# A change to a kernel

A Trainium2 kernel in raw Bass. Each change is traced through the code before it is run; then its result is given, and at the end why.

## The inputs

From the reference program:

~~~python
kernel_name = 'mk_sandwich_d1_jaxref_r8_49f40a'
~~~

The reference program's inputs, by name, type and shape:

~~~text
L0_attn_x: float32 [8, 512, 128]
L0_attn_w_qkv: float32 [128, 6144]
L0_attn_w_out: float32 [1024, 128]
L0_ffn_router_W: float32 [128, 15]
L0_ffn_router_b: float32 [15]
L0_ffn_sW1: float32 [128, 128]
L0_ffn_sb1: float32 [128]
L0_ffn_sW2: float32 [128, 128]
L0_ffn_sb2: float32 [128]
L0_ffn_eW1: float32 [15, 128, 128]
L0_ffn_eb1: float32 [15, 128]
L0_ffn_eW2: float32 [15, 128, 128]
L0_ffn_eb2: float32 [15, 128]
~~~

## The kernel

This version passes the check below. Parts that the changes do not touch are left out, as marked.

~~~python
import concourse.bass as bass
from concourse import mybir
from contextlib import ExitStack
P = 128
B, S, D = 8, 512, 128
H = 8
NT = S // P
E = 15
EA = E + 1
TOPK = 3
SCALE = float(D) ** -0.5
EPS = 1e-5
MASKED = -1e30
BIG = 3e38
F32 = mybir.dt.float32
F32R = mybir.dt.float32r
FFN_HEAD = 4
LOOP_HEAD = 6
P_GROUPS = [3], [2], [1, 0]
ROWS = [3, 2, 1, 0]
QKVS = dict(qu=0, ku=1, vu=2, q=3, k=4, v=5)
def castle_moe(nc, x, w_qkv, w_out, router_w, router_b, s_w1, s_b1, s_w2, s_b2, e_w1, e_b1, e_w2, e_b2, out):
    ALU, ACT, AX = mybir.AluOpType, mybir.ActivationFunctionType, mybir.AxisListType
    ctx = ExitStack()
    with ctx:
        def sb(name, shape, dt=F32):
            return ctx.enter_context(nc.sbuf_tensor(name, shape, dt))
        def sem(name):
            return ctx.enter_context(nc.semaphore(name))
# ... lines 30 to 41 left out
        SILU_ROW = (NT - 1) * P
        SILU_SIZE = (NT - 1) * S + P
# ... lines 44 to 66 left out
        half_power = sb("half_power", [P, NT])
        x_in, x_res = sb("x_in", [P, NT, D]), sb("x_res", [P, NT, D])
        xn = sb("xn", [P, NT, D])
        xn_t, xn_hi, xn_lo = sb("xn_t", [P, S]), sb("xn_hi", [P, S], F32R), sb("xn_lo", [P, S], F32R)
# ... lines 71 to 75 left out
        x1n = sb("x1n", [P, NT, D])
        y_t, y_hi, y_lo = sb("y_t", [P, S]), sb("y_hi", [P, S], F32R), sb("y_lo", [P, S], F32R)
        top, route_sum, route_inv = sb("top", [P, NT]), sb("route_sum", [P, NT]), sb("route_inv", [P, NT])
        logits, gates = sb("logits", [P, NT, E]), sb("gates", [P, NT, E])
        above, ties, rank = sb("above", [P, NT, E]), sb("ties", [P, NT, E]), sb("rank", [P, NT, E])
        tied, top8, n_above = sb("tied", [P, NT, E, E]), sb("top8", [P, NT, 8]), sb("n_above", [P, NT])
        cw, cw_t = sb("cw", [P, NT, EA]), sb("cw_t", [EA, S])
        bank = [ctx.enter_context(nc.psum_tensor(f"bank{n}", [P, 512], F32)) for n in range(8)]
        b_att, b_q, b_u, b_la = bank[0], bank[1], bank[2], bank[3]
        b_rows, b_pt = bank[4:6], bank[6:8]
        VALUES_V = [1, 3, 8, 9, 10, 11, 12, 13]
        VALUES_A = [0, 2, 4, 5, 6, 7, 14, 15]
        VALUE_BANK = [5, 4, 7, 5, 4, 7, 5, 4, 7, 0, 1, 4, 5, 7, 6, 0]
        YE_BANK = [bank[6], bank[7], bank[3], bank[1]]
        CW_BEFORE, BIAS_BEFORE = 3, 5
        b_cw = bank[2]
        def value_bank(k):
            return bank[VALUE_BANK[k]]
        names = """w_loaded x_loaded ffn_loaded res_loaded consts_made stored
            wt_made wt_moved_a wt_moved_v prod_made prod_hi prod_lo wu_hi_made w1_hi_made w1_lo_made splits_made silu_zeroed b1_made b1_moved
            xn_ready xt_made xt_moved xhi_made xlo_made x1_ready val_made val_hi val_moved_a val_moved_v
            q_made u_made qhi_made qlo_made u_moved quku_made tanh_la la_made su_made tanh_made silu_made silu_masked
            row_made row_maxed row_exped inv_made row_normed pt_made pt_hi pt_moved att_made att_moved atok_made
            stats_made mv_made var_ready rstd_ready x1n_ready normed_made yt_made yt_moved yhi_made ylo_made
            logits_made logits_moved logits_shifted gates_exped route_step ties_ready ties_masked cw_ready cwt_made cwt_moved bias_made bias_added
            hid_made hid_ready ye_made ye_added result_ready""".split()
        s = {n: sem(n) for n in names}
        for n in QKVS:
            s["w_" + n] = sem("w_" + n)
        def p_blocks(dst, src, rows):
            at = 0
            for i in rows:
                n = min(i + 1, NT - 1)
                yield (dst[:, i * P:i * P + 9 * P].rearrange("p (j q) -> p j q", j=3)[:, 0:n, 0:P] if i <= 1 else
                       dst[:, P:10 * P].rearrange("p (j q) -> p j q", j=3)[:, 0:n, (i - 1) * P:i * P],
                       src[:, at:at + n * P].rearrange("p (j q) -> p j q", q=P))
                at += (i + 1) * P
        def p_bank(h, n):
            return (b_pt[0], b_pt[1], b_u if h == H - 1 else b_q)[n]
        def normalise(dst, tiles, which=range(NT)):
            for t in which:
                last = nc.vector.tensor_scalar(dst[:, t, :], tiles[t], mv[:, t, 0:1], rstd[:, t:t + 1], ALU.subtract, ALU.mult)
            return last
        x_tiles = [x_in[:, t, :] for t in range(NT)]
        att_tiles = [b_pt[0][:, t * P:(t + 1) * P] for t in range(NT)]
        x1_tiles = [x1[:, t, :] for t in range(NT)]
        ffn_tiles = [ffn[:, t, :] for t in range(NT)]
        block = ctx.enter_context(nc.Block())
        xv = x.rearrange("b (t p) d -> b p t d", p=P)
        ov = out.rearrange("b (t p) d -> b p t d", p=P)
        order = ["qu", "ku", "q", "k", "v"]
        PRODUCT_BANK = [4, 5, 6, 7, 2, 3]
        products = [("mu", 0, 1), ("mq", 2, 3), ("wv", 4, None)]
        prod_dst = dict(mu=(mu_hi, mu_lo), mq=(mq_hi, mq_lo), wv=(wv_hi, wv_lo))
        @block.sync
        def _(sp):
            sp.dma_start(x_in[:, :, :], xv[0]).then_inc(s["x_loaded"], 16)
            for n in order[0:2] + ["vu"] + order[2:]:
                sp.dma_start(w_raw[n], w_qkv[:, QKVS[n] * 1024:(QKVS[n] + 1) * 1024]).then_inc(s["w_" + n], 16)
            sp.dma_start(wo_raw[:, :, :], w_out.rearrange("(h p) n -> p h n", p=P)).then_inc(s["w_loaded"], 16)
            sp.dma_start(w1_raw[:, 0:E, :], e_w1.rearrange("e d n -> d e n")).then_inc(s["ffn_loaded"], 16)
            sp.dma_start(w1_raw[:, E, :], s_w1).then_inc(s["ffn_loaded"], 16)
            sp.dma_start(w2[:, 0:E, :], e_w2.rearrange("e d n -> d e n")).then_inc(s["ffn_loaded"], 16)
            sp.dma_start(w2[:, E, :], s_w2).then_inc(s["ffn_loaded"], 16)
            sp.dma_start(b1_raw[0:E, :], e_b1).then_inc(s["ffn_loaded"], 16)
            sp.dma_start(b1_raw[E:EA, :], s_b1.rearrange("(a n) -> a n", a=1)).then_inc(s["ffn_loaded"], 16)
            sp.dma_start(b2[0:E, :], e_b2).then_inc(s["ffn_loaded"], 16)
            sp.dma_start(b2[E:EA, :], s_b2.rearrange("(a n) -> a n", a=1)).then_inc(s["ffn_loaded"], 16)
            sp.dma_start(rw[:, :], router_w).then_inc(s["ffn_loaded"], 16)
            sp.dma_start(rb[:, :], router_b.partition_broadcast(P)).then_inc(s["stored"], 16)
            def load_x(b):
                sp.wait_ge(s["xn_ready"], b)
                sp.dma_start(x_in[:, :, :], xv[b]).then_inc(s["x_loaded"], 16)
            def load_residual(b):
                sp.wait_ge(s["x1_ready"], b)
                sp.dma_start(x_res[:, :, :], xv[b]).then_inc(s["res_loaded"], 16)
            def store(b):
                sp.wait_ge(s["result_ready"], b + 1)
                sp.dma_start(ov[b], result[:, :, :]).then_inc(s["stored"], 16)
            load_x(1)
            sp.dma_start(x_res[:, :, :], xv[0]).then_inc(s["res_loaded"], 16)
            with sp.Fori(0, B - 2) as b:
                load_x(b + 2)
                load_residual(b + 1)
                store(b)
            load_residual(B - 1)
            store(B - 2)
            store(B - 1)
            sp.wait_ge(s["stored"], 16 * (B + 1))
        @block.gpsimd
        def _(pool):
# ... lines 167 to 182 left out
            def inv_sqrt(n):
                pool.wait_ge(s["var_ready"], n)
                g.tensor_tensor(rstd[:, :], var_eps[:, :], half_power[:, :], ALU.pow).then_inc(s["rstd_ready"], 1)
            def whole(dst, hi, lo):
                return g.tensor_tensor(dst, hi.bitcast(F32), lo.bitcast(F32), ALU.add)
            def whole_x(n):
                pool.wait_ge(s["xlo_made"], n)
                whole(xn_t[:, :], xn_hi[:, :], xn_lo[:, :]).then_inc(s["xt_moved"], 1)
            def whole_y(b):
                pool.wait_ge(s["ylo_made"], b + 1)
                whole(y_t[:, :], y_hi[:, :], y_lo[:, :]).then_inc(s["yt_moved"], 1)
            def finish(b):
                pool.wait_ge(s["stored"], 16 * b + 16)
                pool.wait_ge(s["normed_made"], 2 * b + 2)
                g.tensor_tensor(result[:, :, :], normed[:, :, :], x1[:, :, :], ALU.add).then_inc(s["result_ready"], 1)
            def add_attention(b):
                pool.wait_ge(s["res_loaded"], 16 * b + 16)
                pool.wait_ge(s["normed_made"], 2 * b + 1)
                g.tensor_tensor(x1[:, :, :], normed[:, :, :], x_res[:, :, :], ALU.add).then_inc(s["x1_ready"], 1)
            def mask_silu(h):
                pool.reg_add(silu_count, silu_count, 1)
                pool.wait_ge(s["consts_made"], 8)
                pool.wait_ge(s["silu_made"], silu_count)
                g.affine_select(out=diag[h % 2], in_=diag[h % 2], compare_op=ALU.is_ge, fill=MASKED, base=0,
                                pattern=[[0, NT], [-1, P]], channel_multiplier=1).then_inc(s["silu_masked"], 1)
            def head(b, h, masks=True, norm=None, routing=None):
                for n, i in enumerate(ROWS):
                    if n == 2 and routing is not None:
                        mask_ties(routing)
                    pool.reg_add(row_count, row_count, 1)
                    pool.wait_ge(s["consts_made"], 8)
                    pool.wait_ge(s["inv_made"], row_count)
                    g.tensor_scalar(probs[i], probs[i], row_inv[:, i:i + 1], 1.0,
                                    ALU.mult, ALU.mult).then_inc(s["row_normed"], 1)
                if norm is not None:
                    inv_sqrt(norm)
                if masks:
                    mask_silu(h + 1)
            def mask_ties(b):
                pool.wait_ge(s["ties_ready"], b + 1)
                pairs = [P, NT, E, E]
                g.tensor_tensor(tied[:, :, :, :], ties[:, :, :].unsqueeze(2).to_broadcast(pairs),
                                lower[:, :, :].unsqueeze(1).to_broadcast(pairs), ALU.mult).then_inc(s["ties_masked"], 1)
# ... lines 226 to 258 left out
        def _(pe):
            mm = nc.tensor.matmul
            def mm3(dst, a_hi, a_lo, c_hi, c_lo, start=True, stop=True, skip=False):
                mm(dst, a_lo, c_hi, start=start, stop=False, skip_group_check=skip)
                mm(dst, a_hi, c_lo, start=False, stop=False, skip_group_check=skip)
                return mm(dst, a_hi, c_hi, start=False, stop=stop, skip_group_check=skip)
            def tile(t):
                return slice(t * P, (t + 1) * P)
            def transpose_x():
                for t in range(NT):
                    last = nc.tensor.transpose(b_q[:, tile(t)], xn[:, t, :], ident[:, :])
                last.then_inc(s["xt_made"], 1)
            def value_group(k, b):
                before = [n for n in range(k) if VALUE_BANK[n] == VALUE_BANK[k]]
                if before:
                    wait_values(before[-1], b)
                elif VALUE_BANK[k] == 1:
                    pe.wait_ge(s["qlo_made"], H * b + 1)
                if k == 14:
                    pe.wait_ge(s["b1_moved"], 1)
                    if not isinstance(b, int):
                        pe.wait_ge(s["normed_made"], 2 * b - 1)
                hi, lo = ((wu_hi, wu_lo), (wv_hi, wv_lo))[k // 8]
                t, half = (k % 8) // 2, k % 2
                c = slice(half * 512, half * 512 + 512)
                mm3(value_bank(k)[:, :], xn_hi[:, tile(t)], xn_lo[:, tile(t)], hi[:, c], lo[:, c])\
                    .then_inc(s["val_made"], 1)
            def wait_values(k, b):
                if k in VALUES_V:
                    pe.wait_ge(s["val_moved_v"], len(VALUES_V) * b + VALUES_V.index(k) + 1)
                else:
                    pe.wait_ge(s["val_moved_a"], len(VALUES_A) * b + VALUES_A.index(k) + 1)
            def project_u(h):
                c = slice(h * D, (h + 1) * D)
                mm3(b_u[:, :], mu_hi[:, c], mu_lo[:, c], xn_hi[:, :], xn_lo[:, :]).then_inc(s["u_made"], 1)
            def project_q(h):
                c = slice(h * D, (h + 1) * D)
                mm3(b_q[:, :], mq_hi[:, c], mq_lo[:, c], xn_hi[:, :], xn_lo[:, :]).then_inc(s["q_made"], 1)
            def lookahead_logits(g1, first_of=None):
                pe.wait_ge(s["u_moved"], g1)
                if first_of is not None:
                    pe.wait_ge(s["xt_moved"], first_of + 1)
                if not isinstance(g1, int) or g1 > 1:
                    pe.wait_ge(s["silu_made"], g1 - 1)
                for t in range(NT):
                    last = mm(b_la[:, tile(t)], xn_t[:, tile(t)], qu_t[:, tile(t)], start=True, stop=True)
                last.then_inc(s["quku_made"], 1)
            def lookahead_sum(h, g1):
                pe.wait_ge(s["la_made"], g1)
                for t in range(NT):
                    last = mm(b_la[:, tile(t)], la_t[:, t, :], vu[:, t, h * D:(h + 1) * D], start=True, stop=True)
                last.then_inc(s["su_made"], 1)
            def score_row(n):
                i = ROWS[n]
                w = (i + 1) * P
                mm3(b_rows[n % 2][:, 0:w], q_hi[:, tile(i)], q_lo[:, tile(i)], xn_hi[:, 0:w], xn_lo[:, 0:w])\
                    .then_inc(s["row_made"], 1)
            def transpose_rows(rows, dst, signal=True):
                at = 0
                for i in rows:
                    for j in range(i + 1):
                        last = nc.tensor.transpose(dst[:, at:at + P], probs[i][:, tile(j)], ident[:, :])
                        at += P
                last.then_inc(s["pt_made"], 1)
            def attend(h, j):
                c = slice(h * D, (h + 1) * D)
                first, end = h == 0 and j == 0, h == H - 1 and j == NT - 1
                if j == NT - 1:
                    return mm(b_att[:, j * P:S], vp_last[:, c], p_last[h % 2], start=first, stop=end, skip_group_check=True)
                at = slice(4 * j * P, (3 * j + NT) * P)
                return mm3(b_att[:, j * P:S], vp_hi[:, j, c], vp_lo[:, j, c], p_hi[h % 2][:, at], p_lo[h % 2][:, at],
                           start=first, stop=end, skip=True)
            def hidden_layer(e):
                mm3(b_rows[e % 2][:, :], w1_hi[:, e, :], w1_lo[:, e, :], y_hi[:, :], y_lo[:, :]).then_inc(s["hid_made"], 1)
            def output_layer(b, e):
                pe.wait_ge(s["hid_ready"], EA * b + e + 1)
                if e < 4 and not isinstance(b, int):
                    if e == 2:
                        pe.wait_ge(s["silu_made"], H * b + H + FFN_HEAD + 1)
                    else:
                        pe.wait_ge(s["pt_moved"], 3 * (H * b + H + FFN_HEAD) - {0: 2, 1: 1, 3: 0}[e])
                if e >= 4:
                    pe.wait_ge(s["ye_added"], EA * b + e - 3)
                for t in range(NT):
                    last = mm(YE_BANK[e % 4][:, tile(t)], hidden[e % 2][:, tile(t)], w2[:, e, :], start=True, stop=True)
                last.then_inc(s["ye_made"], 1)
            pe.wait_ge(s["consts_made"], 8)
            for k in range(10):
                m, half = k // 2, k % 2
                if half == 0:
                    pe.wait_ge(s["w_" + order[m]], 16)
                if k >= 4:
                    pe.wait_ge(s["wt_moved_a" if k % 2 == 0 else "wt_moved_v"], (k - 4) // 2 + 1)
                for n in range(4):
                    c = (half * 4 + n) * D
                    last = nc.tensor.transpose(bank[4 + k % 4][:, tile(n)], w_raw[order[m]][:, c:c + D], ident[:, :])
                last.then_inc(s["wt_made"], 1)
                if k == 3:
                    pe.wait_ge(s["xn_ready"], 1)
                    transpose_x()
            pe.wait_ge(s["wt_moved_a"], 5)
            pe.wait_ge(s["wt_moved_v"], 5)
            pe.wait_ge(s["w_loaded"], 16)
            k = 0
            for name, left, right in products:
                for half in range(2):
                    for n in range(4):
                        h = half * 4 + n
                        rhs = wo_raw[:, h, :] if right is None else w_t[:, right, h * D:(h + 1) * D]
                        last = mm(bank[PRODUCT_BANK[k]][:, tile(n)], w_t[:, left, h * D:(h + 1) * D], rhs, start=True, stop=True)
                    last.then_inc(s["prod_made"], 1)
                    k += 1
            def head(b, h, finishing=None, finished=None):
                g0 = H * b + h
                pe.wait_ge(s["qlo_made"], g0 + 1)
                if h == 0:
                    wait_values(11, b)
                score_row(0)
                if h == 0:
                    wait_values(12, b)
                score_row(1)
                if finished is not None and h == FFN_HEAD:
                    pe.wait_ge(s["ye_added"], EA * finished + EA - 1)
                if h < H - 1:
                    lookahead_logits(g0 + 2)
                if h >= 2:
                    pe.wait_ge(s["pt_moved"], 3 * g0 - 1)
                    attend(h - 1, 2)
                    attend(h - 1, 3)
                if finishing is not None and h == 2:
                    router_logits(finishing)
                pe.wait_ge(s["row_maxed"], 4 * g0 + 1)
                score_row(2)
                pe.wait_ge(s["row_maxed"], 4 * g0 + 2)
                score_row(3)
                if h == 0:
                    value_group(14, b)
                    value_group(15, b)
                if h == 1:
                    wait_values(15, b)
                if h:
                    pe.wait_ge(s["pt_moved"], 3 * g0)
                    attend(h - 1, 0)
                if h == H - 1 and not isinstance(b, int):
                    pe.wait_ge(s["xn_ready"], b + 2)
                    transpose_x()
                if finishing is not None and h == 1:
                    transpose_x1n(finishing, b_u)
                if h < H - 1:
                    lookahead_sum(h + 1, g0 + 2)
                    project_q(h + 1)
                if finishing is not None and h == 2:
                    pe.wait_ge(s["logits_moved"], finishing + 1)
                pe.wait_ge(s["row_normed"], 4 * g0 + 1)
                if h == 0:
                    wait_values(14, b)
                transpose_rows(P_GROUPS[0], b_pt[0])
                if h:
                    attend(h - 1, 1)
                pe.wait_ge(s["row_normed"], 4 * g0 + 2)
                if h == 0:
                    wait_values(13, b)
                transpose_rows(P_GROUPS[1], b_pt[1])
                if h < H - 2 and not (finishing is not None and h == 1):
                    project_u(h + 2)
                if h == 1:
                    attend(h - 1, 2)
                    attend(h - 1, 3)
                if finishing is not None and h == 1:
                    pe.wait_ge(s["ylo_made"], finishing + 1)
                    project_u(h + 2)
                if h < H - 1:
                    pe.wait_ge(s["qlo_made"], g0 + 2)
                pe.wait_ge(s["row_normed"], 4 * g0 + 4)
                transpose_rows(P_GROUPS[2], p_bank(h, 2))
            def transpose_x1n(b, dst):
                pe.wait_ge(s["x1n_ready"], b + 1)
                for t in range(NT):
                    last = nc.tensor.transpose(dst[:, tile(t)], x1n[:, t, :], ident[:, :])
                last.then_inc(s["yt_made"], 1)
            def router_logits(b):
                pe.wait_ge(s["yt_moved"], b + 1)
                for t in range(NT):
                    c = slice(t * 16, t * 16 + E)
                    last = mm(b_u[:, c], y_t[:, tile(t)], rw[:, :], start=True, stop=True)
                last.then_inc(s["logits_made"], 1)
            def transpose_gates(b):
                pe.wait_ge(s["cw_ready"], b + 1)
                if not isinstance(b, int):
                    pe.wait_ge(s["u_moved"], H * b + H + FFN_HEAD + 2)
                for t in range(NT):
                    last = nc.tensor.transpose(b_cw[0:EA, tile(t)], cw[:, t, :], ident[:, :])
                last.then_inc(s["cwt_made"], 1)
            def gated_biases(b):
                pe.wait_ge(s["cwt_moved"], b + 1)
                for t in range(NT):
                    last = mm(b_cw[:, tile(t)], cw_t[:, tile(t)], b2[:, :], start=True, stop=True)
                last.then_inc(s["bias_made"], 1)
            def experts(b):
                pe.wait_ge(s["w1_lo_made"], 2)
                pe.wait_ge(s["b1_moved"], 1)
                hidden_layer(0)
                hidden_layer(1)
                for e in range(EA):
                    if e == CW_BEFORE:
                        transpose_gates(b)
                    if e == BIAS_BEFORE:
                        gated_biases(b)
                    output_layer(b, e)
                    if e + 2 < EA:
                        hidden_layer(e + 2)
            def attend_last(b):
                pe.wait_ge(s["pt_moved"], 3 * (H * b + H))
                for j in range(NT):
                    last = attend(H - 1, j)
                last.then_inc(s["att_made"], 1)
            def attention_tokens(b):
                pe.wait_ge(s["att_moved"], b + 1)
                for t in range(NT):
                    last = nc.tensor.transpose(b_pt[0][:, tile(t)], att_t[:, tile(t)], ident[:, :])
                last.then_inc(s["atok_made"], 1)
            pe.wait_ge(s["prod_lo"], 6)
            pe.wait_ge(s["xlo_made"], 1)
            pe.wait_ge(s["splits_made"], 1)
            for k in range(8):
                value_group(k, 0)
            project_u(0)
            project_q(0)
            lookahead_logits(1, first_of=0)
            for k in range(8, 12):
                value_group(k, 0)
            wait_values(3, 0)
            wait_values(7, 0)
            lookahead_sum(0, 1)
            project_u(1)
            for k in range(12, 14):
                value_group(k, 0)
            pe.wait_ge(s["ffn_loaded"], 16 * 9)
            nc.tensor.transpose(b_pt[0][:, 0:EA], b1_raw[:, :], ident[0:EA, 0:EA]).then_inc(s["b1_made"], 1)
            for h in range(LOOP_HEAD):
                head(0, h)
            with pe.Fori(0, B - 1) as b:
                for h in range(LOOP_HEAD, H):
                    head(b, h)
                pe.wait_ge(s["xlo_made"], b + 2)
                value_group(0, b + 1)
                value_group(1, b + 1)
                pe.wait_ge(s["pt_moved"], 3 * (H * b + H) - 1)
                value_group(2, b + 1)
                value_group(3, b + 1)
                attend_last(b)
                project_u(0)
                value_group(4, b + 1)
                project_q(0)
                value_group(5, b + 1)
                lookahead_logits(H * b + H + 1, first_of=b + 1)
                attention_tokens(b)
                value_group(6, b + 1)
                value_group(7, b + 1)
                value_group(8, b + 1)
                wait_values(3, b + 1)
                wait_values(7, b + 1)
                lookahead_sum(0, H * b + H + 1)
                project_u(1)
                for k in range(9, 14):
                    value_group(k, b + 1)
                for h in range(FFN_HEAD):
                    head(b + 1, h, finishing=b)
                pe.wait_ge(s["qlo_made"], H * (b + 1) + FFN_HEAD + 1)
                experts(b)
                for h in range(FFN_HEAD, LOOP_HEAD):
                    head(b + 1, h, finished=b)
            for h in range(LOOP_HEAD, H):
                head(B - 1, h)
            attend_last(B - 1)
            attention_tokens(B - 1)
            transpose_x1n(B - 1, b_u)
            router_logits(B - 1)
            experts(B - 1)
        @block.scalar
        def _(act):
            a = nc.scalar.activation
            def move_x(n):
                act.wait_ge(s["xt_made"], n)
                a(xn_hi[:, :], b_q[:, :], ACT.Copy).then_inc(s["xhi_made"], 1)
            def move_values(k, made):
                act.wait_ge(s["val_made"], made)
                t, half = (k % 8) // 2, k % 2
                c = slice(half * 512, half * 512 + 512)
                if 8 <= k < 14:
                    a(vp_hi[:, t, c], value_bank(k)[:, :], ACT.Copy).then_inc(s["val_hi"], 1)
                else:
                    a(vu[:, t, c] if k < 8 else vp_last[:, c], value_bank(k)[:, :], ACT.Copy).then_inc(s["val_moved_a"], 1)
            def move_u(g1):
                act.wait_ge(s["u_made"], g1)
                a(qu_t[:, :], b_u[:, :], ACT.Copy).then_inc(s["u_moved"], 1)
            def q_high(g1):
                act.wait_ge(s["q_made"], g1)
                a(q_hi[:, :], b_q[:, :], ACT.Copy).then_inc(s["qhi_made"], 1)
            def tanh_logits(g1):
                act.wait_ge(s["quku_made"], g1)
                a(b_la[:, :], b_la[:, :], ACT.Tanh, scale=0.5).then_inc(s["tanh_la"], 1)
            def tanh_sums(g1):
                act.wait_ge(s["su_made"], g1)
                a(tanh_su[:, :, :], b_la[:, :].rearrange("p (t q) -> p t q", t=NT), ACT.Tanh, scale=-1.0)\
                    .then_inc(s["tanh_made"], 1)
            act.wait_ge(s["w_vu"], 16)
            a(wu_hi[:, :], w_raw["vu"], ACT.Copy).then_inc(s["wu_hi_made"], 1)
            for k in range(0, 10, 2):
                act.wait_ge(s["wt_made"], k + 1)
                a(w_t[:, k // 2, 0:512], bank[4 + k % 4][:, :], ACT.Copy).then_inc(s["wt_moved_a"], 1)
                if k == 2:
                    move_x(1)
            for k in range(6):
                act.wait_ge(s["prod_made"], k + 1)
                hi = prod_dst[products[k // 2][0]][0]
                a(hi[:, (k % 2) * 512:(k % 2) * 512 + 512], bank[PRODUCT_BANK[k]][:, :], ACT.Copy,
                  scale=1.0 if k >= 4 else SCALE).then_inc(s["prod_hi"], 1)
            def head(b, h, finishing=None):
                g0 = H * b + h
                for n, i in enumerate(ROWS):
                    act.wait_ge(s["row_maxed"], 4 * g0 + n + 1)
                    a(probs[i], probs[i], ACT.Exp, bias=neg_max[:, i:i + 1], scale=-1.0,
                      accum_out=row_sum[:, i:i + 1]).then_inc(s["row_exped"], 1)
                    if n == 0 and h < H - 1:
                        tanh_logits(g0 + 2)
                    if n == 1 and h == 0:
                        move_values(14, 16 * b + 15)
                if finishing is not None and h == 1:
                    move_x1n(finishing, b_u)
                if h < H - 1:
                    tanh_sums(g0 + 2)
                    q_high(g0 + 2)
                    if h == 0:
                        move_values(15, 16 * b + 16)
                elif not isinstance(b, int):
                    move_x(b + 2)
                if finishing is not None and h == 2:
                    exp_gates(finishing)
                for n, rows in enumerate(P_GROUPS):
                    if n == 2 and h < H - 2:
                        move_u(g0 + 3)
                    act.wait_ge(s["pt_made"], 3 * g0 + n + 1)
                    if 3 in rows:
                        a(p_last[h % 2], b_pt[0][:, 3 * P:4 * P], ACT.Copy)
                    for dst, src in p_blocks(p_hi[h % 2], p_bank(h, n), rows):
                        last = a(dst, src, ACT.Copy)
                    last.then_inc(s["pt_hi"], 1)
            def move_x1n(b, src):
                act.wait_ge(s["yt_made"], b + 1)
                a(y_hi[:, :], src[:, :], ACT.Copy).then_inc(s["yhi_made"], 1)
            def exp_gates(b):
                act.wait_ge(s["logits_shifted"], b + 1)
                a(gates[:, :, :], logits[:, :, :], ACT.Exp).then_inc(s["gates_exped"], 1)
            def relu(b, e):
                act.wait_ge(s["hid_made"], EA * b + e + 1)
                a(hidden[e % 2][:, :], b_rows[e % 2][:, :], ACT.Relu, bias=b1[:, e:e + 1]).then_inc(s["hid_ready"], 1)
            def experts(b):
                for e in range(EA):
                    if e == CW_BEFORE + 2:
                        act.wait_ge(s["cwt_made"], b + 1)
                        a(cw_t[:, :], b_cw[0:EA, :], ACT.Copy).then_inc(s["cwt_moved"], 1)
                    relu(b, e)
# ... lines 622 to 632 left out
            act.wait_ge(s["b1_made"], 1)
            a(b1[:, :], b_pt[0][:, 0:EA], ACT.Copy).then_inc(s["b1_moved"], 1)
            a(w1_hi[:, :, :], w1_raw[:, :, :], ACT.Copy).then_inc(s["w1_hi_made"], 1)
            for h in range(LOOP_HEAD):
# ... lines 637 to 665 left out
        def _(dve):
# ... lines 667 to 672 left out
            dve.reg_mov(row_count, 0)
            def norm_stats(tiles, which=range(NT)):
                for t in which:
                    last = v.bn_stats(stats[:, t, :], tiles[t])
                if t == NT - 1:
                    last.then_inc(s["stats_made"], 1)
            def norm_aggregate():
                dve.reg_add(norm_count, norm_count, 1)
                dve.wait_ge(s["consts_made"], 8)
                dve.wait_ge(s["stats_made"], norm_count)
                for t in range(NT):
                    last = v.bn_aggr(mv[:, t, :], stats[:, t, :])
                last.then_inc(s["mv_made"], 1)
                dve.wait_ge(s["mv_made"], norm_count)
                v.tensor_scalar(var_eps[:, :], mv[:, :, 1], EPS, None, ALU.add).then_inc(s["var_ready"], 1)
            def low_part(dst, src, hi):
                return v.tensor_tensor(dst, src, hi.bitcast(F32), ALU.subtract)
            def x_low(n):
                dve.wait_ge(s["xhi_made"], n)
                low_part(xn_lo[:, :], b_q[:, :], xn_hi[:, :]).then_inc(s["xlo_made"], 1)
            def move_values(k, made):
                dve.wait_ge(s["val_made"], made)
                v.tensor_copy(vu[:, k // 2, 512:1024], value_bank(k)[:, :]).then_inc(s["val_moved_v"], 1)
            def value_low(k, b):
                dve.wait_ge(s["val_hi"], 6 * b + k - 7)
                t, half = (k % 8) // 2, k % 2
                c = slice(half * 512, half * 512 + 512)
                low_part(vp_lo[:, t, c], value_bank(k)[:, :], vp_hi[:, t, c]).then_inc(s["val_moved_v"], 1)
            def p_low(h, n, made):
                dve.wait_ge(s["pt_hi"], made)
                rows = P_GROUPS[n]
                for (dst, src), (hi, _) in zip(p_blocks(p_lo[h % 2], p_bank(h, n), rows), p_blocks(p_hi[h % 2], p_bank(h, n), rows)):
                    last = low_part(dst, src, hi)
                last.then_inc(s["pt_moved"], 1)
            def q_low(g1):
                dve.wait_ge(s["qhi_made"], g1)
                low_part(q_lo[:, :], b_q[:, :], q_hi[:, :]).then_inc(s["qlo_made"], 1)
            def lookahead(g1):
                dve.wait_ge(s["tanh_la"], g1)
                v.scalar_tensor_tensor(la_t[:, :, :], b_la[:, :].rearrange("p (t q) -> p t q", t=NT), 1.0,
                                       quarter[:, :, :], ALU.add, ALU.mult).then_inc(s["la_made"], 1)
            def silu(g1, h):
                dve.wait_ge(s["silu_zeroed"], 1)
                dve.wait_ge(s["tanh_made"], g1)
                v.scalar_tensor_tensor(diag[h % 2], tanh_su[:, :, :], 1.0, b_la[:, :].rearrange("p (t q) -> p t q", t=NT),
                                       ALU.subtract, ALU.mult).then_inc(s["silu_made"], 1)
            dve.wait_ge(s["x_loaded"], 16)
            dve.wait_ge(s["consts_made"], 8)
            norm_stats(x_tiles)
            norm_aggregate()
            dve.wait_ge(s["rstd_ready"], 1)
            normalise(xn, x_tiles).then_inc(s["xn_ready"], 1)
            for k in range(1, 10, 2):
                dve.wait_ge(s["wt_made"], k + 1)
                v.tensor_copy(w_t[:, k // 2, 512:1024], bank[4 + k % 4][:, :]).then_inc(s["wt_moved_v"], 1)
                if k == 3:
                    x_low(1)
                    dve.wait_ge(s["wu_hi_made"], 1)
                    low_part(wu_lo[:, :], w_raw["vu"], wu_hi[:, :]).then_inc(s["splits_made"], 1)
            for k in range(6):
                dve.wait_ge(s["prod_hi"], k + 1)
                hi, lo = prod_dst[products[k // 2][0]]
                c = slice((k % 2) * 512, (k % 2) * 512 + 512)
                v.scalar_tensor_tensor(lo[:, c], bank[PRODUCT_BANK[k]][:, :], 1.0 if k >= 4 else SCALE,
                                       hi[:, c].bitcast(F32), ALU.mult, ALU.subtract).then_inc(s["prod_lo"], 1)
            def max_row(n, h):
                i = ROWS[n]
                w = (i + 1) * P
                dve.reg_add(row_count, row_count, 1)
                dve.wait_ge(s["consts_made"], 8)
                dve.wait_ge(s["row_made"], row_count)
                v.tensor_tensor_reduce(out=probs[i], in0=b_rows[n % 2][:, 0:w], in1=neg_silu[h % 2][i],
                                       scale=-1.0, scalar=BIG, op0=ALU.add, op1=ALU.min,
                                       accum_out=neg_max[:, i:i + 1]).then_inc(s["row_maxed"], 1)
            def invert_sum(n, g0):
                i = ROWS[n]
                dve.wait_ge(s["row_exped"], 4 * g0 + n + 1)
                v.reciprocal(row_inv[:, i:i + 1], row_sum[:, i:i + 1]).then_inc(s["inv_made"], 1)
            def head(b, h, finishing=None, finished=None):
                g0 = H * b + h
                routing = h if finishing is not None else None
                dve.wait_ge(s["silu_masked"], g0 + 1)
                max_row(0, h)
                if routing == 3:
                    largest_gates()
                max_row(1, h)
                if routing == 3:
                    compare_gates()
                if h not in (0, FFN_HEAD) or (h and isinstance(b, int)):
                    p_low(h - 1, 2, 3 * g0)
                if routing == 3:
                    count_above()
                invert_sum(0, g0)
                stat_tiles, norm, ended = None, None, None
                if finishing is not None and h == 0:
                    dve.wait_ge(s["x1_ready"], finishing + 1)
                    stat_tiles, norm = x1_tiles, (x1n, x1_tiles, 4 * finishing + 4)
                if finishing is not None and h == 1:
                    ended = x1n, x1_tiles, s["x1n_ready"]
                if finished is not None and h == FFN_HEAD:
                    stat_tiles, norm = ffn_tiles, (normed, ffn_tiles, 4 * finished + 5)
                if finished is not None and h == FFN_HEAD + 1:
                    ended = normed, ffn_tiles, s["normed_made"]
                if h == H - 2 and not isinstance(b, int):
                    dve.wait_ge(s["x_loaded"], 16 * b + 32)
                    stat_tiles, norm = x_tiles, (xn, x_tiles, 4 * b + 2)
                if h == H - 1 and not isinstance(b, int):
                    ended = xn, x_tiles, s["xn_ready"]
                if stat_tiles:
                    norm_stats(stat_tiles, (0, 1))
                if ended:
                    normalise(ended[0], ended[1], (2, 3)).then_inc(ended[2], 1)
                if h < H - 1:
                    lookahead(g0 + 2)
                invert_sum(1, g0)
                max_row(2, h)
                if routing == 2:
                    add_router_bias(finishing)
                max_row(3, h)
                if routing == 2:
                    max_logit()
                if stat_tiles:
                    norm_stats(stat_tiles, (2, 3))
                invert_sum(2, g0)
                if routing == 2:
                    shift_logits()
                invert_sum(3, g0)
                if stat_tiles:
                    norm_aggregate()
                if finishing is not None and h == 1:
                    x1n_low(finishing, b_u)
                if h < H - 1:
                    silu(g0 + 2, h + 1)
                    q_low(g0 + 2)
                elif not isinstance(b, int):
# ... lines 808 to 822 left out
                if norm:
                    dve.wait_ge(s["rstd_ready"], norm[2])
                    normalise(norm[0], norm[1], (0, 1))
                if h == H - 1 or (h == FFN_HEAD - 1 and not isinstance(b, int)):
                    p_low(h, 2, 3 * g0 + 3)
                if routing == 3:
                    choose_experts()
            def x1n_low(b, src):
                dve.wait_ge(s["yhi_made"], b + 1)
                low_part(y_lo[:, :], src[:, :], y_hi[:, :]).then_inc(s["ylo_made"], 1)
            wide, pairs = [P, NT, E], [P, NT, E, E]
            def step(ins):
                ins.then_inc(s["route_step"], 1)
                dve.reg_add(step_count, step_count, 1)
            def wait_step():
                dve.wait_ge(s["consts_made"], 8)
                dve.wait_ge(s["route_step"], step_count)
            def add_router_bias(b):
                dve.wait_ge(s["stored"], 16)
                dve.wait_ge(s["logits_made"], b + 1)
                raw = b_u[:, 0:NT * 16].rearrange("p (t e) -> p t e", t=NT)[:, :, 0:E]
                v.tensor_tensor(logits[:, :, :], raw, rb[:, :].unsqueeze(1).to_broadcast(wide), ALU.add)\
                    .then_inc(s["logits_moved"], 1)
                dve.reg_add(logit_count, logit_count, 1)
            def max_logit():
                dve.wait_ge(s["consts_made"], 8)
                dve.wait_ge(s["logits_moved"], logit_count)
                step(v.tensor_reduce(top[:, :], logits[:, :, :], AX.X, ALU.max))
            def shift_logits():
                wait_step()
                v.tensor_tensor(logits[:, :, :], logits[:, :, :], top[:, :].unsqueeze(2).to_broadcast(wide), ALU.subtract)\
                    .then_inc(s["logits_shifted"], 1)
            def sum_gates(b):
                dve.wait_ge(s["gates_exped"], b + 1)
                step(v.tensor_reduce(route_sum[:, :], gates[:, :, :], AX.X, ALU.add))
            def invert_gate_sum():
                wait_step()
                step(v.reciprocal(route_inv[:, :], route_sum[:, :]))
            def scale_gates():
                wait_step()
                step(v.tensor_tensor(gates[:, :, :], gates[:, :, :], route_inv[:, :].unsqueeze(2).to_broadcast(wide), ALU.mult))
            def largest_gates():
                wait_step()
                for t in range(NT):
                    last = v.max(top8[:, t, :], gates[:, t, :])
                step(last)
            def compare_gates():
                kth = top8[:, :, TOPK - 1:TOPK].to_broadcast(wide)
                wait_step()
                v.tensor_tensor(above[:, :, :], gates[:, :, :], kth, ALU.is_gt)
                step(v.tensor_tensor(ties[:, :, :], gates[:, :, :], kth, ALU.is_equal))
            def count_above():
                wait_step()
                v.tensor_reduce(n_above[:, :], above[:, :, :], AX.X, ALU.add).then_inc(s["ties_ready"], 1)
            def rank_ties(b):
                dve.wait_ge(s["ties_masked"], b + 1)
                step(v.tensor_reduce(rank[:, :, :], tied[:, :, :, :], AX.X, ALU.add))
            def rank_all():
                wait_step()
                step(v.tensor_tensor(rank[:, :, :], rank[:, :, :], n_above[:, :].unsqueeze(2).to_broadcast(wide), ALU.add))
            def keep_first_ties():
                wait_step()
                step(v.scalar_tensor_tensor(ties[:, :, :], rank[:, :, :], float(TOPK), ties[:, :, :], ALU.is_lt, ALU.mult))
            def choose_experts():
                wait_step()
                step(v.tensor_tensor(ties[:, :, :], ties[:, :, :], above[:, :, :], ALU.add))
                wait_step()
                v.tensor_tensor(cw[:, :, 0:E], ties[:, :, :], gates[:, :, :], ALU.mult).then_inc(s["cw_ready"], 1)
            def experts(b):
                dve.wait_ge(s["cw_ready"], b + 1)
                for e in range(EA):
# ... lines 894 to 902 left out
                    for t in range(NT):
                        made, weight = YE_BANK[e % 4][:, t * P:(t + 1) * P], cw[:, t, e:e + 1]
                        if e == 0:
                            last = v.tensor_scalar(ffn[:, t, :], made, weight, None, ALU.mult)
                        else:
                            last = v.scalar_tensor_tensor(ffn[:, t, :], made, weight, ffn[:, t, :], ALU.mult, ALU.add)
                    last.then_inc(s["ye_added"], 1)
                dve.wait_ge(s["ye_added"], EA * b + EA)
            def move_attention(b):
                dve.wait_ge(s["att_made"], b + 1)
                v.tensor_copy(att_t[:, :], b_att[:, :]).then_inc(s["att_moved"], 1)
            def norm_attention(b, n):
                dve.wait_ge(s["rstd_ready"], n)
                normalise(normed, att_tiles).then_inc(s["normed_made"], 1)
            for k in (1, 3):
                move_values(k, k + 1)
            q_low(1)
            lookahead(1)
            for k in range(8, 11):
                value_low(k, 0)
            silu(1, 0)
            for k in range(11, 14):
                value_low(k, 0)
            for h in range(LOOP_HEAD):
                head(0, h)
            with dve.Fori(0, B - 1) as b:
                for h in range(LOOP_HEAD, H):
                    head(b, h)
                v0 = 16 * b + 17
                move_values(1, v0 + 1)
                move_values(3, v0 + 3)
                move_attention(b)
                q_low(H * b + H + 1)
                lookahead(H * b + H + 1)
                dve.wait_ge(s["atok_made"], b + 1)
                norm_stats(att_tiles)
                norm_aggregate()
                value_low(8, b + 1)
                norm_attention(b, 4 * b + 3)
                silu(H * b + H + 1, 0)
                for k in range(9, 14):
                    value_low(k, b + 1)
                for h in range(FFN_HEAD):
                    head(b + 1, h, finishing=b)
                experts(b)
                for h in range(FFN_HEAD, LOOP_HEAD):
                    head(b + 1, h, finished=b)
            for h in range(LOOP_HEAD, H):
                head(B - 1, h)
            last_b = B - 1
            move_attention(last_b)
            dve.wait_ge(s["atok_made"], last_b + 1)
            norm_stats(att_tiles)
            norm_aggregate()
            norm_attention(last_b, 4 * last_b + 2)
# ... lines 958 to 960 left out
            dve.wait_ge(s["x1_ready"], last_b + 1)
            norm_stats(x1_tiles)
            norm_aggregate()
            dve.wait_ge(s["rstd_ready"], 4 * last_b + 3)
            normalise(x1n, x1_tiles).then_inc(s["x1n_ready"], 1)
            x1n_low(last_b, b_u)
            add_router_bias(last_b)
            max_logit()
# ... lines 969 to 979 left out
            experts(last_b)
            norm_stats(ffn_tiles)
            norm_aggregate()
            dve.wait_ge(s["rstd_ready"], 4 * last_b + 4)
            normalise(normed, ffn_tiles).then_inc(s["normed_made"], 1)
            dve.wait_ge(s["stored"], 16 * last_b + 16)
            dve.wait_ge(s["normed_made"], 2 * last_b + 2)
            v.tensor_tensor(result[:, :, :], normed[:, :, :], x1[:, :, :], ALU.add).then_inc(s["result_ready"], 1)
_INS = ["x", "w_qkv", "w_out", "router_W", "router_b", "sW1", "sb1", "sW2", "sb2", "eW1", "eb1", "eW2", "eb2"]
def kernel(**inputs):
# ... lines 990 to 994 left out
    for n in _INS:
        a = np.ascontiguousarray(inputs[("L0_attn_" if n in _INS[:3] else "L0_ffn_") + n])
        arrays[f"in_{n}"] = a
        args.append(nc.dram_tensor(f"in_{n}", a.shape, F32, kind="ExternalInput").ap())
    args.append(nc.dram_tensor("out", (B, S, D), F32, kind="ExternalOutput").ap())
# ... lines 1000 to 1002 left out
~~~

## The check

Each version is built for the chip and then run in the instruction-level simulator with its race detector on. The run must end, and the outputs must be finite and agree with the reference within bounds. A version can fail by a data race, a semaphore race, a deadlock, NaN or inf, wrong values, a read of memory that it has not written, or a refusal by the build. The simulator fills memory that was never written with NaN and refuses most reads of bytes that still belong to an earlier tile.

## Change 1, to the kernel above

~~~diff
--- before.py
+++ after.py
@@ -85,7 +85,7 @@
         b_rows, b_pt = bank[4:6], bank[6:8]
         VALUES_V = [1, 3, 8, 9, 10, 11, 12, 13]
         VALUES_A = [0, 2, 4, 5, 6, 7, 14, 15]
-        VALUE_BANK = [5, 4, 7, 5, 4, 7, 5, 4, 7, 0, 1, 4, 5, 7, 6, 0]
+        VALUE_BANK = [5, 4, 7, 5, 4, 7, 5, 4, 7, 4, 5, 0, 1, 7, 6, 0]
         YE_BANK = [bank[6], bank[7], bank[3], bank[1]]
         CW_BEFORE, BIAS_BEFORE = 3, 5
         b_cw = bank[2]
@@ -111,7 +111,7 @@
                        src[:, at:at + n * P].rearrange("p (j q) -> p j q", q=P))
                 at += (i + 1) * P
         def p_bank(h, n):
-            return (b_pt[0], b_pt[1], b_u if h == H - 1 else b_q)[n]
+            return (b_pt[0], b_pt[1], b_u if h >= H - 2 else b_q)[n]
         def normalise(dst, tiles, which=range(NT)):
             for t in which:
                 last = nc.vector.tensor_scalar(dst[:, t, :], tiles[t], mv[:, t, 0:1], rstd[:, t:t + 1], ALU.subtract, ALU.mult)
@@ -124,13 +124,14 @@
         xv = x.rearrange("b (t p) d -> b p t d", p=P)
         ov = out.rearrange("b (t p) d -> b p t d", p=P)
         order = ["qu", "ku", "q", "k", "v"]
-        PRODUCT_BANK = [4, 5, 6, 7, 2, 3]
+        PRODUCT_BANK = [2, 3, 0, 6, 7, 1]
         products = [("mu", 0, 1), ("mq", 2, 3), ("wv", 4, None)]
         prod_dst = dict(mu=(mu_hi, mu_lo), mq=(mq_hi, mq_lo), wv=(wv_hi, wv_lo))
         @block.sync
         def _(sp):
-            sp.dma_start(x_in[:, :, :], xv[0]).then_inc(s["x_loaded"], 16)
             for n in order[0:2] + ["vu"] + order[2:]:
+                if n == order[1]:
+                    sp.dma_start(x_in[:, :, :], xv[0]).then_inc(s["x_loaded"], 16)
                 sp.dma_start(w_raw[n], w_qkv[:, QKVS[n] * 1024:(QKVS[n] + 1) * 1024]).then_inc(s["w_" + n], 16)
             sp.dma_start(wo_raw[:, :, :], w_out.rearrange("(h p) n -> p h n", p=P)).then_inc(s["w_loaded"], 16)
             sp.dma_start(w1_raw[:, 0:E, :], e_w1.rearrange("e d n -> d e n")).then_inc(s["ffn_loaded"], 16)
@@ -320,9 +321,8 @@
                         last = nc.tensor.transpose(dst[:, at:at + P], probs[i][:, tile(j)], ident[:, :])
                         at += P
                 last.then_inc(s["pt_made"], 1)
-            def attend(h, j):
+            def attend(h, j, first=False, end=False):
                 c = slice(h * D, (h + 1) * D)
-                first, end = h == 0 and j == 0, h == H - 1 and j == NT - 1
                 if j == NT - 1:
                     return mm(b_att[:, j * P:S], vp_last[:, c], p_last[h % 2], start=first, stop=end, skip_group_check=True)
                 at = slice(4 * j * P, (3 * j + NT) * P)
@@ -356,11 +356,14 @@
                 if k == 3:
                     pe.wait_ge(s["xn_ready"], 1)
                     transpose_x()
-            pe.wait_ge(s["wt_moved_a"], 5)
-            pe.wait_ge(s["wt_moved_v"], 5)
-            pe.wait_ge(s["w_loaded"], 16)
             k = 0
             for name, left, right in products:
+                moved = (left if right is None else right) + 1
+                pe.wait_ge(s["wt_moved_a"], moved)
+                pe.wait_ge(s["wt_moved_v"], moved)
+                if right is None:
+                    pe.wait_ge(s["w_loaded"], 16)
+                    pe.wait_ge(s["xlo_made"], 1)
                 for half in range(2):
                     for n in range(4):
                         h = half * 4 + n
@@ -372,10 +375,10 @@
                 g0 = H * b + h
                 pe.wait_ge(s["qlo_made"], g0 + 1)
                 if h == 0:
-                    wait_values(11, b)
+                    wait_values(9, b)
                 score_row(0)
                 if h == 0:
-                    wait_values(12, b)
+                    wait_values(10, b)
                 score_row(1)
                 if finished is not None and h == FFN_HEAD:
                     pe.wait_ge(s["ye_added"], EA * finished + EA - 1)
@@ -398,7 +401,7 @@
                     wait_values(15, b)
                 if h:
                     pe.wait_ge(s["pt_moved"], 3 * g0)
-                    attend(h - 1, 0)
+                    attend(h - 1, 0, first=h == 1)
                 if h == H - 1 and not isinstance(b, int):
                     pe.wait_ge(s["xn_ready"], b + 2)
                     transpose_x()
@@ -427,7 +430,7 @@
                 if finishing is not None and h == 1:
                     pe.wait_ge(s["ylo_made"], finishing + 1)
                     project_u(h + 2)
-                if h < H - 1:
+                if h < H - 2:
                     pe.wait_ge(s["qlo_made"], g0 + 2)
                 pe.wait_ge(s["row_normed"], 4 * g0 + 4)
                 transpose_rows(P_GROUPS[2], p_bank(h, 2))
@@ -468,19 +471,22 @@
                     if e + 2 < EA:
                         hidden_layer(e + 2)
             def attend_last(b):
+                pe.wait_ge(s["pt_moved"], 3 * (H * b + H) - 1)
+                attend(H - 1, 2)
+                attend(H - 1, 3)
                 pe.wait_ge(s["pt_moved"], 3 * (H * b + H))
-                for j in range(NT):
-                    last = attend(H - 1, j)
-                last.then_inc(s["att_made"], 1)
+                attend(H - 1, 0)
+                attend(H - 1, 1, end=True).then_inc(s["att_made"], 1)
             def attention_tokens(b):
                 pe.wait_ge(s["att_moved"], b + 1)
                 for t in range(NT):
                     last = nc.tensor.transpose(b_pt[0][:, tile(t)], att_t[:, tile(t)], ident[:, :])
                 last.then_inc(s["atok_made"], 1)
+            pe.wait_ge(s["splits_made"], 1)
+            value_group(0, 0)
+            value_group(1, 0)
             pe.wait_ge(s["prod_lo"], 6)
-            pe.wait_ge(s["xlo_made"], 1)
-            pe.wait_ge(s["splits_made"], 1)
-            for k in range(8):
+            for k in range(2, 8):
                 value_group(k, 0)
             project_u(0)
             project_q(0)
@@ -510,9 +516,9 @@
                 project_u(0)
                 value_group(4, b + 1)
                 project_q(0)
+                attention_tokens(b)
                 value_group(5, b + 1)
                 lookahead_logits(H * b + H + 1, first_of=b + 1)
-                attention_tokens(b)
                 value_group(6, b + 1)
                 value_group(7, b + 1)
                 value_group(8, b + 1)
@@ -758,6 +764,8 @@
                 max_row(1, h)
                 if routing == 3:
                     compare_gates()
+                if h == 0:
+                    value_low(13, b)
                 if h not in (0, FFN_HEAD) or (h and isinstance(b, int)):
                     p_low(h - 1, 2, 3 * g0)
                 if routing == 3:
@@ -778,9 +786,9 @@
                     stat_tiles, norm = x_tiles, (xn, x_tiles, 4 * b + 2)
                 if h == H - 1 and not isinstance(b, int):
                     ended = xn, x_tiles, s["xn_ready"]
-                if stat_tiles:
+                if stat_tiles and h != FFN_HEAD:
                     norm_stats(stat_tiles, (0, 1))
-                if ended:
+                if ended and h != FFN_HEAD + 1:
                     normalise(ended[0], ended[1], (2, 3)).then_inc(ended[2], 1)
                 if h < H - 1:
                     lookahead(g0 + 2)
@@ -789,10 +797,12 @@
                 if routing == 2:
                     add_router_bias(finishing)
                 max_row(3, h)
+                if ended and h == FFN_HEAD + 1:
+                    normalise(ended[0], ended[1], (2, 3)).then_inc(ended[2], 1)
                 if routing == 2:
                     max_logit()
                 if stat_tiles:
-                    norm_stats(stat_tiles, (2, 3))
+                    norm_stats(stat_tiles, range(4) if h == FFN_HEAD else (2, 3))
                 invert_sum(2, g0)
                 if routing == 2:
                     shift_logits()
@@ -921,7 +931,7 @@
             for k in range(8, 11):
                 value_low(k, 0)
             silu(1, 0)
-            for k in range(11, 14):
+            for k in range(11, 13):
                 value_low(k, 0)
             for h in range(LOOP_HEAD):
                 head(0, h)
@@ -933,14 +943,14 @@
                 move_values(3, v0 + 3)
                 move_attention(b)
                 q_low(H * b + H + 1)
-                lookahead(H * b + H + 1)
                 dve.wait_ge(s["atok_made"], b + 1)
                 norm_stats(att_tiles)
+                lookahead(H * b + H + 1)
                 norm_aggregate()
                 value_low(8, b + 1)
                 norm_attention(b, 4 * b + 3)
                 silu(H * b + H + 1, 0)
-                for k in range(9, 14):
+                for k in range(9, 13):
                     value_low(k, b + 1)
                 for h in range(FFN_HEAD):
                     head(b + 1, h, finishing=b)
~~~

### Trace

1. The hunks in order.
   - `VALUE_BANK`: group 9 moves to bank 4, 10 to 5, 11 to 0, 12 to 1.
   - `p_bank`: head 6 now also uses `b_u` (bank 2) for its third P group.
   - `PRODUCT_BANK` becomes 2, 3, 0, 6, 7, 1.
   - `x_in` load is issued after the `qu` load.
   - `attend` takes `first`/`end` as arguments.
   - Product waits are split per product; `xlo_made` is waited before `wv`.
   - Head 0 waits for values 9 and 10 instead of 11 and 12.
   - The late `qlo_made` wait is limited to `h < H - 2`.
   - `attend_last` runs j = 2, 3, 0, 1.
   - Values 0 and 1 precede `prod_lo` 6 in the prologue.
   - `attention_tokens` precedes value 5.
   - DVE: `value_low(13)` moves into head 0; FFN statistics and the normalise of tiles 2, 3 come later; `lookahead` follows the attention statistics.

2. Value groups through the new banks. The bank 4 list is 1, 4, 7, 9, so group 9 waits for 7 on `val_moved_a`. Bank 5 is 0, 3, 6, 10, so group 10 waits for 6. Bank 0 is 11, 15; bank 1 is 12; bank 7 is 2, 5, 8, 13. Group 12 takes the `elif VALUE_BANK[k] == 1` branch, `qlo_made >= H*b + 1`, which covers `q_high` and `q_low` reading `b_q`. Group 11 has no wait. In the prologue bank 0 last held product 2, closed by `prod_lo` 6. In the loop it held attention, read by `move_attention`, and `attention_tokens(b)`, earlier on PE, waits on `att_moved`. Group 15 waits for 11, which is count 8b+6.

3. Do score rows overwrite values? `score_row(0)` writes bank 4, whose last value is 9, and `wait_values(9)` asks 8b+4. `score_row(1)` writes bank 5, last value 10, with 8b+5. Both match the order 1, 3, 8, 9, 10 in `VALUES_V`. Rows 2 and 3 reuse the same banks after `row_maxed`.

4. Bank 1 in head 0: value 12 is no longer waited on by name before `project_q(1)`. Does anything order it? `lookahead_sum(1, g0+2)` stands just before and waits `la_made`. DVE issues that `lookahead` in head 0, after `value_low(12)` and even after the new `value_low(13)`. The Trainium skill's PSUM page calls the VectorE queue strict FIFO, and the signal comes from an engine instruction at completion, so the earlier read is finished. ACT's read of the bank is chained through `val_hi`.

5. `value_low(13, b)` in head 0 waits `val_hi >= 6b + 6`: 6 for b = 0, 12 for 1, 48 for 7. It runs once per b, because `head(·, 0)` is called once in the prologue and once each trip, so `val_moved_v` still gains 8 per batch. Could it block? ACT's move of 13 needs PE group 13, issued before PE head 0 and waiting only on value 8. In ACT's printed head only 14 and 15 appear; the calls for 8 to 13 are unseen. The old DVE needed 13 even before head 0, and PE head 0 reaches its 13 wait only after scores 2 and 3. DVE has passed `max_row(0)` and `max_row(1)` by then. No cycle.

6. Bank 2 for head 6's third group. PE writes it after `lookahead_logits(g0+2)`, which waits `u_moved >= 8b + 8`, the move of head 7's u. No `project_u` follows in heads 6 or 7. DVE reads it in `p_low(6, 2)` in head 7; PE head 7 waits `pt_moved >= 3*g0` before writing `b_u` again. PE, ACT and DVE all take the bank from `p_bank`. The removed `qlo_made` wait guarded `b_q`, which head 6 no longer overwrites there; head 7 opens with `qlo_made >= g0 + 1` before its `transpose_x`.

7. Products. `mu` reads `w_t` 0 and 1 with both moved counts at 2, `mq` reads 2 and 3 with counts of 4, `wv` reads 4 with counts of 5. Bank 6 last held transpose 6, ACT's fourth move; bank 7 held transpose 7, DVE's fourth; both are covered. Bank 1 held the x transpose, covered by `xlo_made` 1. Banks 0, 2, 3 were untouched. `wo_raw` has `w_loaded`. ACT and DVE finish the ten moves without needing a product.

8. Values 0 and 1 early: banks 5 and 4 last held transposes 9 and 8, both moved at counts of 5. Inputs: `xlo_made` 1 was passed at `wv`, `splits_made` 1 gives `wu_lo` and, through `wu_hi_made`, `wu_hi`. Value 2 in bank 7 follows `prod_lo` 6. The overlay of SBUF names is in unseen lines; PE signals `val_made` after its products, so PE reads of `w_t` and `wo_raw` precede the first `vu` write.

9. Attention flags. `first=h == 1` at `attend(h - 1, 0)` gives start on head 0, j 0, issued before j 1, 2, 3 of head 0 as before. Columns 0 to 511 are covered by that start, so the rest accumulate. `attend_last` takes 2 and 3 after `pt_moved` 3(8b+8)-1, when rows 3 and 2 are moved; causal keys 2 and 3 need only those rows. Then 0 and 1 follow the full count, and the last matmul signals `att_made`, with FIFO completion on PE.

10. Moved `attention_tokens(b)`: it waits `att_moved`, which DVE raises after `move_values(1)` and `(3)`, whose groups are already issued, and `move_attention`. DVE's `q_low` needs `project_q(0)`, also earlier. DVE then waits `atok_made`, then `tanh_la`; PE issues `attention_tokens` before the `lookahead_logits` that ACT's `tanh_la` follows, so the queues agree. Bank 6 is free after the full `pt_moved`.

11. FFN norm. Head 4: `norm_stats(range(4))` ends at t = 3, raising `stats_made` once, and the aggregate follows. Head 5: tiles 2, 3 normalise after `max_row(3)`, before head 6 changes `mv` or `rstd`. Suppose Pool's unseen `finish(b)` stands ahead of its head 5: can DVE reach `max_row(3)`? PE's scores 2 and 3 precede its `row_normed >= 4*g0 + 1`, `invert_sum(1)` needs only ACT, and the mask for head 5 was issued in Pool head 4. So nothing there depends on Pool's head 5.

12. The x load merely trails one weight DMA; its own semaphore still counts 16. The changed PSUM accesses traced above are ordered by printed waits, given the counts that the unseen ACT calls raise. The riskiest is value 12 in `b_q` before `project_q(1)`, closed by the `la_made` wait in `lookahead_sum`. The forecast is a pass, with the unseen ACT and Pool lines as the remaining doubt.

Verdict before the run: it passes the check (chance of passing: 87 in 100).

### Result

The version passed the check.

## Why change 1 passed

A near version failed with a data race:

~~~text
PsumBankConflict: PSUM bank conflict (core 0): PE WRITE(bank4) and the earlier Activation READ(bank4) both use PSUM bank 4, partitions 0-31, and nothing orders them: the earlier instruction is Activation instruction #7 and engine PE is only synchronized with Activation instructions through #5.
Prior Instruction I-2249 : ACT Activation wait:S[wt_made]>=9 out=[dt.float32@work_set+4096:[[7168, 128], [1, 512]]] in=[dt.float32@bank4_set:[[512, 128], [1, 512]], 0, 1, 0] func=ActivationFunctionType.Copy  update:S[wt_moved_a]++1
[cut]
~~~

From that version to this one (the hunks that bear on the fault; 8 others are left out):

~~~diff
--- before.py
+++ after.py
@@ -125,5 +125,5 @@
         ov = out.rearrange("b (t p) d -> b p t d", p=P)
         order = ["qu", "ku", "q", "k", "v"]
-        PRODUCT_BANK = [4, 5, 6, 7, 2, 3]
+        PRODUCT_BANK = [2, 3, 0, 6, 7, 1]
         products = [("mu", 0, 1), ("mq", 2, 3), ("wv", 4, None)]
         prod_dst = dict(mu=(mu_hi, mu_lo), mq=(mq_hi, mq_lo), wv=(wv_hi, wv_lo))
~~~

The easiest place to break is the weakened wait before the products. `pe.wait_ge(s["wt_moved_a"], moved)` asks only 2 for `mu` and 4 for `mq`, while weight transposes 8 and 9 still sit in banks 4 and 5 (`bank[4 + k % 4]`). What keeps it right is `PRODUCT_BANK = [2, 3, 0, 6, 7, 1]`. `mu` and the first `mq` half use banks that no transpose touched. The second `mq` half uses bank 6, whose last reader is ACT's fourth move. `wv` uses bank 7 after counts of 5 and bank 1 after `xlo_made` 1.

The near version kept `[4, 5, 6, 7, 2, 3]`. Its message names ACT's read of bank 4, instruction #7, waiting `wt_made` 9: the move of transpose 8. Counting `wu_hi`, `move_x` and the moves, PE's knowledge through #5 is `wt_moved_a` 3, taken before transpose 8; `mu`'s wait for 2 adds nothing. The PE writer is not printed; likely it is the first `mu` product.

The deciding rule, from the message and the PSUM page, is that two engines on one bank and quadrant must be ordered.

The trace in hindsight. The forecast was right. Step 7 decided it: it matched each product bank to the move counts asked before it (2, 4, 5), and those recount correctly. Step 12 ranked value 12 in `b_q` as riskiest; that access is closed by `la_made`, but the near run shows the tighter spot was the product banks. Step 5 rested partly on left-out ACT calls for values 8 to 13, step 8 on the unseen SBUF layout, and step 11 on a supposed place for Pool's `finish(b)`. The pass settles those doubts for the simulator only; a chip was not run.

To carry over. When one full wait is split into smaller counts per product, check for every PSUM bank that the product writes whether its last reader falls within the smaller count, not only whether the product's inputs do.
